# A change to a kernel

A Trainium2 kernel in Tile for eight cores. Each change is traced through the code before it is run; then its result is given, and at the end why.

## The inputs

From the reference program:

~~~python
kernel_name = 'mk_seq_preln_d1_jaxref_r8_c82277'
_drawn_inputs = setup_float32
def setup_float32(seed: int=0):
    np.random.seed(seed)
    _w = jnp.asarray
    def _L0_attn_setup():
        import jax, jax.numpy as jnp
        import numpy as np
        D_ATT_IN = 128
        NUM_HEADS = 16
        D_Q = 64
        D_V = 64
        D_MODEL = 128
        def _trunc_normal(key, shape, std):
            return jax.random.truncated_normal(key, -3.0, 3.0, shape, dtype=jnp.float32) * std
        key = jax.random.key(0)
        k_x, k_q, k_k, k_v, k_o = jax.random.split(key, 5)
        def init_w(k, out_f, in_f):
            s = np.sqrt(2.0 / (in_f + out_f))
            return _trunc_normal(k, (out_f, in_f), s)
        return {'in_features': jax.random.normal(k_x, (4, 256, D_ATT_IN), dtype=jnp.float32), 'w_q': init_w(k_q, NUM_HEADS * D_Q, D_ATT_IN), 'w_k': init_w(k_k, NUM_HEADS * D_Q, D_ATT_IN), 'w_v': init_w(k_v, NUM_HEADS * D_V, D_ATT_IN), 'w_o': init_w(k_o, D_MODEL, NUM_HEADS * D_V)}
    _L0_attn_in = _L0_attn_setup()
    def _L0_ffn_setup():
        import jax, jax.numpy as jnp
        import numpy as np
        E, K, D, H = (8, 2, 128, 256)
        B, S = (1, 128)
        def _grouped_swiglu(x_sorted, counts, w1, w2, w3):
            if hasattr(jax.lax, 'ragged_dot'):
                gs = counts.astype(jnp.int32)
                h = jax.nn.silu(jax.lax.ragged_dot(x_sorted, w1, gs)) * jax.lax.ragged_dot(x_sorted, w3, gs)
                return jax.lax.ragged_dot(h, w2, gs)
            pos = jnp.arange(x_sorted.shape[0])
            eid = jnp.searchsorted(jnp.cumsum(counts), pos, side='right')
            out = jnp.zeros((x_sorted.shape[0], w2.shape[-1]), x_sorted.dtype)
            for e in range(w1.shape[0]):
                xm = jnp.where((eid == e)[:, None], x_sorted, 0.0)
                he = jax.nn.silu(xm @ w1[e]) * (xm @ w3[e])
                out = out + he @ w2[e]
            return out
        key = jax.random.key(0)
        k0, k1, k2, k3, k4 = jax.random.split(key, 5)
        sD = 1.0 / np.sqrt(D)
        sH = 1.0 / np.sqrt(H)
        return {'hidden_states': jax.random.normal(k0, (B, S, D), jnp.float32), 'gate_w': jax.random.normal(k1, (E, D), jnp.float32) * sD, 'w1': jax.random.normal(k2, (E, D, H), jnp.float32) * sD, 'w2': jax.random.normal(k3, (E, H, D), jnp.float32) * sH, 'w3': jax.random.normal(k4, (E, D, H), jnp.float32) * sD}
    _L0_ffn_in = _L0_ffn_setup()
    _d = {'L0_attn_in_features': _L0_attn_in['in_features'], 'L0_attn_w_q': _L0_attn_in['w_q'], 'L0_attn_w_k': _L0_attn_in['w_k'], 'L0_attn_w_v': _L0_attn_in['w_v'], 'L0_attn_w_o': _L0_attn_in['w_o'], 'L0_ffn_gate_w': _L0_ffn_in['gate_w'], 'L0_ffn_w1': _L0_ffn_in['w1'], 'L0_ffn_w2': _L0_ffn_in['w2'], 'L0_ffn_w3': _L0_ffn_in['w3']}
    _x0 = _d['L0_attn_in_features']
    _d['L0_attn_in_features'] = jax.random.normal(jax.random.fold_in(jax.random.key(0), 1), (4, 1024, 128), dtype=_x0.dtype)
    del _x0
    return _d
def setup_float32(seed=0):
    import zlib
    import numpy as np
    out = dict(_drawn_inputs(seed))
    spreads = {}
    factors = {}
    for name, (base, spread) in spreads.items():
        noise = np.random.default_rng([zlib.crc32(name.encode()), seed]).standard_normal(out[name].shape)
        drawn = base * np.exp(spread * noise) if base else spread * noise
        out[name] = jnp.asarray(drawn.astype(out[name].dtype))
    for name, factor in factors.items():
        out[name] = (out[name] * factor).astype(out[name].dtype)
    return out
def setup_inputs():
    return {k: jnp.asarray(v).astype(jnp.bfloat16) for k, v in setup_float32(0).items()}
~~~

## The kernel

This version passes the check below.

~~~python
from contextlib import ExitStack
import concourse.bass as bass
from concourse import mybir
F32 = mybir.dt.float32
BF16 = mybir.dt.bfloat16
AF = mybir.ActivationFunctionType
OP = mybir.AluOpType
AX = mybir.AxisListType
ET = mybir.EngineType
NEG = -1e30
def input_shard_spec():
    return {"L0_attn_in_features": (("core_a", "core_b"), None, None)}
def kernel(tc, ins, outs):
    nc = tc.nc
    x = ins["L0_attn_in_features"]
    wq, wk, wv, wo = (ins["L0_attn_w_" + c] for c in "qkvo")
    gw, w1, w2, w3 = (ins["L0_ffn_" + c] for c in ("gate_w", "w1", "w2", "w3"))
    out = outs[0]
    act = nc.scalar.activation
    mm = nc.tensor.matmul
    vec, pool = nc.vector, nc.gpsimd
    with ExitStack() as es:
        cp = es.enter_context(tc.sbuf_pool(name="const", bufs=1))
        wp = es.enter_context(tc.sbuf_pool(name="work", bufs=10))
        psM = es.enter_context(tc.psum_pool(name="psM", bufs=1))
        psO = es.enter_context(tc.psum_pool(name="psO", bufs=2))
        psE = es.enter_context(tc.psum_pool(name="psE", bufs=3))
        psS = es.enter_context(tc.psum_pool(name="psS", bufs=2))
        xall = cp.tile([128, 4, 2, 128], BF16, name="xall")
        xr = x[0].rearrange("(t p r) d -> p t r d", t=4, r=2)
        wqs = cp.tile([128, 8, 128], BF16, name="wqs")
        wks = cp.tile([128, 8, 128], BF16, name="wks")
        wvs = cp.tile([128, 8, 128], BF16, name="wvs")
        wos = cp.tile([128, 128, 8], BF16, name="wos")
        gws = cp.tile([128, 128], BF16, name="gws")
        w1s = cp.tile([128, 8, 128, 2], BF16, name="w1s")
        w3s = cp.tile([128, 8, 128, 2], BF16, name="w3s")
        w2s = cp.tile([128, 8, 2, 128], BF16, name="w2s")
        xq = cp.tile([128, 4, 128], BF16, name="xq")
        xn = cp.tile([128, 8, 128], BF16, name="xn")
        xnT = cp.tile([128, 8, 128], BF16, name="xnT")
        A = cp.tile([128, 128], BF16, name="A")
        B = cp.tile([128, 128], BF16, name="B")
        woT = cp.tile([128, 8, 128], BF16, name="woT")
        gwT = cp.tile([128, 8], BF16, name="gwT")
        QT = cp.tile([128, 4, 128], BF16, name="QT")
        V = cp.tile([128, 8, 132], BF16, name="V")
        eps = cp.tile([128, 1], F32, name="eps")
        mhalf = cp.tile([128, 2], F32, name="mhalf")
        zero = cp.tile([128, 512], BF16, name="zero")
        ident = cp.tile([128, 128], BF16, name="ident")
        maskS = cp.tile([128, 2, 128], BF16, name="maskS")
        maskT = cp.tile([128, 2, 128], BF16, name="maskT")
        x1 = cp.tile([128, 4, 128], F32, name="x1")
        xn2 = cp.tile([128, 4, 128], BF16, name="xn2")
        xn2T = cp.tile([128, 4, 128], BF16, name="xn2T")
        wr = cp.tile([128, 4, 8], BF16, name="wr")
        rsm = cp.tile([128, 4], F32, name="rsm")
        every = cp.tile([128, 4, 8, 128], BF16, name="every")
        def bank(pl, tag, shape, dt=F32):
            return pl.tile(shape, dt, name=tag)
        def dummy(n, ap):
            for _ in range(n):
                mm(ap, zero[:, 0:128], zero[:], start=True, stop=True, skip_group_check=True)
        nc.scalar.preload_act_table_set("natural_log_exp_and_others")
        nc.sync.dma_start(out=xall[:, 0:2], in_=xr[:, 0:2])
        nc.scalar.dma_start(out=xall[:, 2:4], in_=xr[:, 2:4])
        nc.sync.dma_start(out=wks[:], in_=wk.rearrange("(p c) i -> p c i", c=8))
        nc.scalar.dma_start(out=wqs[:], in_=wq.rearrange("(p c) i -> p c i", c=8))
        nc.sync.dma_start(out=wos[:], in_=wo.rearrange("m (p c) -> m p c", c=8))
        nc.sync.dma_start(out=wvs[:], in_=wv.rearrange("(p c) i -> p c i", c=8))
        vec.memset(zero[:], 0.0)
        vec.memset(eps[:], 1e-5)
        vec.memset(V[:, :, 128:129], 1.0)
        vec.memset(gws[:], 0.0)
        nc.sync.dma_start(out=gws[0:8, :], in_=gw[:, :])
        nc.sync.dma_start(out=w1s[:], in_=w1.rearrange("e d (p c) -> d e p c", c=2))
        nc.sync.dma_start(out=w3s[:], in_=w3.rearrange("e d (p c) -> d e p c", c=2))
        nc.sync.dma_start(out=w2s[:], in_=w2.rearrange("e (p c) d -> p e c d", c=2))
        group = [list(range(8))]
        cc = es.enter_context(tc.collective(replica_groups=group, shared_outs=[every[:]], sems=4))
        xblk = [xall[:, j // 2, j % 2] for j in range(8)]
        with tc.manual_schedule(engines={ET.PE, ET.Activation, ET.DVE, ET.Pool}):
            h_ac = nc.scalar.snap(nc.scalar.partition_id() % 2, min_val=0, max_val=1)
            pool.memset(ident[:], 0.0)
            pool.affine_select(
                out=ident[:], in_=ident[:], compare_op=OP.not_equal, fill=1.0, base=0, pattern=[[-1, 128]], channel_multiplier=1
            )
            h_pl = pool.snap(pool.partition_id() % 2, min_val=0, max_val=1)
            mwS = cp.tile([128, 129], BF16, name="mwS")
            mwT = cp.tile([128, 129], BF16, name="mwT")
            pool.memset(mwS[:], 0.0)
            pool.affine_select(
                out=mwS[:], in_=mwS[:], compare_op=OP.is_ge, fill=NEG, base=0, pattern=[[-1, 129]], channel_multiplier=1
            )
            pool.memset(mwT[:], 0.0)
            pool.affine_select(
                out=mwT[:], in_=mwT[:], compare_op=OP.is_ge, fill=NEG, base=-1, pattern=[[1, 129]], channel_multiplier=-1
            )
            pool.tensor_copy(maskS[:, 0], mwS[:, 0:128])
            pool.tensor_copy(maskS[:, 1], mwS[:, bass.ds(1 - h_pl, 128)])
            pool.tensor_copy(maskT[:, 0], mwT[:, 1:129])
            pool.tensor_copy(maskT[:, 1], mwT[:, bass.ds(h_pl, 128)])
            pool.memset(mhalf[:], -0.5)
            st1 = cp.tile([128, 8, 6], F32, name="st1")
            mv1 = cp.tile([128, 8, 2], F32, name="mv1")
            ls1 = cp.tile([128, 8], F32, name="ls1")
            rs1 = cp.tile([128, 8], F32, name="rs1")
            def stats(js):
                for j in js:
                    vec.bn_stats(out=st1[:, j], in_=xblk[j])
            def aggr(js):
                for j in js:
                    vec.bn_aggr(out=mv1[:, j], in_=st1[:, j])
            def rstd(hf):
                c = slice(4 * hf, 4 * hf + 4)
                act(ls1[:, c], mv1[:, c, 1], AF.Ln, bias=eps[:])
                act(rs1[:, c], ls1[:, c], AF.Exp, scale=-0.5)
            nm1 = cp.tile([128, 8], F32, name="nm1")
            def shift(hf):
                c = slice(4 * hf, 4 * hf + 4)
                vec.scalar_tensor_tensor(nm1[:, c], mv1[:, c, 0], -1.0, rs1[:, c], OP.mult, OP.mult)
            def norm(e, js):
                for j in js:
                    e.tensor_scalar(xn[:, j], xblk[j], rs1[:, j : j + 1], nm1[:, j : j + 1], OP.mult, OP.add)
            a_ps = bank(psO, "o", [128, 128])
            wt0 = bank(psO, "o", [128, 512])
            dummy(9, wt0[:])
            stats(range(0, 4))
            aggr(range(0, 4))
            rstd(0)
            stats(range(4, 7))
            shift(0)
            norm(pool, (3,))
            norm(vec, (0, 1))
            act(xn[:, 2], xblk[2], AF.Identity, scale=rs1[:, 2:3], bias=nm1[:, 2:3])
            stats((7,))
            aggr(range(4, 8))
            for c in range(8):
                mm(a_ps[:], wqs[:, c], wks[:, c], start=c == 0, stop=c == 7)
            act(A[:], a_ps[:], AF.Copy, scale=1.0 / 32.0)
            t0 = bank(psM, "m", [128, 4, 128], BF16)
            for j in (0, 1, 2, 3):
                nc.tensor.transpose(t0[:, j], xn[:, j], ident[:])
            vec.tensor_copy(xnT[:, 0:4], t0[:])
            rstd(1)
            q0 = bank(psE, "e", [128, 2, 2, 128])
            mm(q0[:].rearrange("d t r q -> d (t r q)"), A[:], xnT[:, 0:4], start=True, stop=True)
            def q_copy(hf, q):
                nc.scalar.copy(
                    QT[:, 2 * hf : 2 * hf + 2], q[:, :, bass.ds(h_ac, 1), :].rearrange("d t a q -> d t (a q)")
                )
            q_copy(0, q0)
            shift(1)
            norm(pool, (7,))
            norm(vec, (4, 5, 6))
            pool.tensor_copy(xq[:], xall[:, :, bass.ds(h_pl, 1), :].rearrange("p t a d -> p t (a d)"))
            def scores(t, b):
                nk = 2 * t + 2
                n = min(4, nk - b)
                last = b + n == nk
                s = bank(psS, "s", [128, 4, 128])
                mm(s[:, 0:n], QT[:, t], xnT[:, b : b + n], start=True, stop=not last)
                if last:
                    mm(s[:, n - 2 : n], ident[:], maskS[:], start=False, stop=True)
                return s
            mx = cp.tile([128, 4, 4], F32, name="mx")
            ngm = cp.tile([128, 4], BF16, name="ngm")
            def rowmax(t, b, s, j0=0, n=None):
                n = n or min(4, 2 * t + 2 - b)
                i = b // 4 if n == 4 or t == 2 else (b + j0) // 2
                dst = mx[:, t, i : i + 1] if t >= 2 else ngm[:, t : t + 1]
                vec.tensor_reduce(dst, s[:, j0 : j0 + n].rearrange("q j k -> q (j k)"), AX.X, OP.max, negate=True)
            def rowmin(t, n):
                vec.tensor_reduce(ngm[:, t : t + 1], mx[:, t, 0:n], AX.X, OP.min)
            def scores_t(t, b):
                nk = 2 * t + 2
                n = min(4, nk - b)
                st = bank(psE, "e", [128, 4, 128])
                for j in range(n):
                    mm(st[:, j], xnT[:, b + j], QT[:, t], start=j == 0, stop=False, skip_group_check=True)
                if b + n == nk:
                    mm(st[:, n - 2 : n], ident[:], maskT[:], start=False, stop=False, skip_group_check=True)
                return st
            def sub_max(t, b, st):
                n = min(4, 2 * t + 2 - b)
                mm(
                    st[:, 0:n],
                    ngm[:, t : t + 1].to_broadcast([128, 128]),
                    ident[:].unsqueeze(1).to_broadcast([128, n, 128]),
                    start=False,
                    stop=True,
                    skip_group_check=True,
                )
            pts = [cp.tile([128, 2 * t + 2, 128], BF16, name="pt%d" % t) for t in range(4)]
            def probs(t, b, st):
                n = min(4, 2 * t + 2 - b)
                act(pts[t][:, b : b + n], st[:, 0:n], AF.Exp)
            def attend(t):
                nk = 2 * t + 2
                o = bank(psO, "o", [128, 129])
                for j in range(nk):
                    mm(o[:], pts[t][:, j], V[:, j, 0:129], start=j == 0, stop=j == nk - 1)
                return o
            rds = [cp.tile([128, 1], F32, name="rd%d" % t) for t in range(4)]
            def denom(t, o):
                vec.reciprocal(rds[t][:], o[:, 128:129])
            def residual(t, o):
                vec.scalar_tensor_tensor(x1[:, t], o[:, 0:128], rds[t][:], xq[:, t], OP.mult, OP.add)
            def values(j0):
                v = bank(psM, "m", [128, 4, 128])
                for j in range(4):
                    mm(v[:, j], xnT[:, j0 + j], B[:], start=j == 0, stop=j == 3, skip_group_check=True)
                nc.scalar.copy(V[:, j0 : j0 + 4, 0:128], v[:])
            wa_ps = bank(psM, "m", [128, 4, 128], BF16)
            for c in range(4):
                nc.tensor.transpose(wa_ps[:, c], wos[:, :, c], ident[:])
            wb_ps = bank(psO, "o", [128, 4, 128], BF16)
            for c in range(4):
                nc.tensor.transpose(wb_ps[:, c], wos[:, :, 4 + c], ident[:])
            s0 = scores(0, 0)
            vec.tensor_copy(woT[:, 0:4], wa_ps[:])
            nc.scalar.copy(woT[:, 4:8], wb_ps[:])
            t1 = bank(psO, "o", [128, 4, 128], BF16)
            for j in range(4):
                nc.tensor.transpose(t1[:, j], xn[:, 4 + j], ident[:])
            s1 = scores(1, 0)
            rowmax(0, 0, s0)
            vec.tensor_copy(xnT[:, 4:8], t1[:])
            rowmax(1, 0, s1)
            b_ps = bank(psO, "o", [128, 128])
            for c in range(8):
                mm(b_ps[:], wvs[:, c], woT[:, c], start=c == 0, stop=c == 7)
            nc.scalar.copy(B[:], b_ps[:])
            q1 = bank(psE, "e", [128, 2, 2, 128])
            mm(q1[:].rearrange("d t r q -> d (t r q)"), A[:], xnT[:, 4:8], start=True, stop=True)
            q_copy(1, q1)
            st0 = scores_t(0, 0)
            sub_max(0, 0, st0)
            probs(0, 0, st0)
            g_ps = bank(psO, "o", [128, 128], BF16)
            nc.tensor.transpose(g_ps[:], gws[:], ident[:])
            vec.tensor_copy(gwT[:], g_ps[:, 0:8])
            s2a = scores(2, 0)
            rowmax(2, 0, s2a)
            values(0)
            s2b = scores(2, 4)
            rowmax(2, 4, s2b)
            st1_ = scores_t(1, 0)
            sub_max(1, 0, st1_)
            probs(1, 0, st1_)
            s3a = scores(3, 0)
            o0 = attend(0)
            rowmin(2, 2)
            denom(0, o0)
            rowmax(3, 0, s3a, 0, 2)
            residual(0, o0)
            st2a = scores_t(2, 0)
            sub_max(2, 0, st2a)
            st2b = scores_t(2, 4)
            sub_max(2, 4, st2b)
            probs(2, 0, st2a)
            probs(2, 4, st2b)
            s3b = scores(3, 4)
            st2 = cp.tile([128, 4, 6], F32, name="st2")
            mv2 = cp.tile([128, 4, 2], F32, name="mv2")
            rs2 = cp.tile([128, 4], F32, name="rs2")
            def ln2_stat(t):
                vec.bn_stats(out=st2[:, t], in_=x1[:, t])
            def ln2_aggr(t):
                vec.bn_aggr(out=mv2[:, t], in_=st2[:, t])
            def ln2_rstd(t0, n):
                c = slice(t0, t0 + n)
                if t0 == 0:
                    act(rs2[:, c], mv2[:, c, 1], AF.Ln, bias=eps[:])
                    act(rs2[:, c], rs2[:, c], AF.Exp, scale=-0.5)
                else:
                    pool.tensor_scalar(rs2[:, c], mv2[:, c, 1], 1e-5, None, OP.add)
                    pool.tensor_tensor(rs2[:, c], rs2[:, c], mhalf[:, 0:n], OP.pow)
            def ln2_apply(t0, n):
                for t in range(t0, t0 + n):
                    vec.tensor_scalar(xn2[:, t], x1[:, t], mv2[:, t, 0:1], rs2[:, t : t + 1], OP.subtract, OP.mult)
            def ln2_turn(t0, n, copy):
                tt = bank(psM, "m", [128, n, 128], BF16)
                for u in range(n):
                    nc.tensor.transpose(tt[:, u], xn2[:, t0 + u], ident[:])
                copy(xn2T[:, t0 : t0 + n], tt[:])
            def logits(t0, n):
                l = bank(psM, "m", [128, n, 8])
                for u in range(n):
                    mm(l[:, u], xn2T[:, t0 + u], gwT[:], start=u == 0, stop=u == n - 1, skip_group_check=True)
                return l
            top = cp.tile([128, 4, 8], F32, name="top")
            df = cp.tile([128, 4, 8], F32, name="df")
            sl = cp.tile([128, 4, 8], F32, name="sl")
            th = cp.tile([128, 4, 8], F32, name="th")
            dn = cp.tile([128, 4, 8], F32, name="dn")
            ex = cp.tile([128, 4, 8], F32, name="ex")
            def route_max(t0, n, l):
                for u in range(n):
                    vec.max(out=top[:, t0 + u], in_=l[:, u])
            def route_cmp(t0, n, l):
                c = slice(t0, t0 + n)
                vec.tensor_tensor(df[:, c], l[:], top[:, c, 0:1].to_broadcast([128, n, 8]), OP.subtract)
                vec.tensor_tensor(sl[:, c], l[:], top[:, c, 1:2].to_broadcast([128, n, 8]), OP.is_ge)
            def route_a(t0, n, l):
                route_max(t0, n, l)
                route_cmp(t0, n, l)
            def route_exp(t0, n):
                c = slice(t0, t0 + n)
                if t0 == 0:
                    act(ex[:, c], df[:, c], AF.Exp)
                else:
                    act(th[:, c], df[:, c], AF.Tanh, scale=0.5)
                    act(dn[:, c], th[:, c], AF.Copy, scale=-1.0, bias=1.0)
            def route_b(t0, n):
                c = slice(t0, t0 + n)
                if t0 == 0:
                    vec.tensor_tensor(wr[:, c], ex[:, c], sl[:, c], OP.mult)
                    return
                vec.reciprocal(dn[:, c], dn[:, c])
                pool.tensor_scalar(th[:, c], th[:, c], 1.0, None, OP.add)
                pool.tensor_tensor(ex[:, c], th[:, c], dn[:, c], OP.mult)
                pool.tensor_tensor(wr[:, c], ex[:, c], sl[:, c], OP.mult)
            def route_sum(hf):
                c = slice(2 * hf, 2 * hf + 2)
                vec.tensor_reduce(rsm[:, c], ex[:, c], AX.X, OP.add)
                vec.reciprocal(rsm[:, c], rsm[:, c])
            dg = [cp.tile([128, 8, 128], BF16, name="dg%d" % t) for t in range(4)]
            xw = [cp.tile([128, 8, 128], BF16, name="xw%d" % t) for t in range(4)]
            def diag(t, e0, e1, e):
                n = e1 - e0
                e.tensor_tensor(
                    dg[t][:, e0:e1],
                    ident[:].unsqueeze(1).to_broadcast([128, n, 128]),
                    wr[:, t, e0:e1].unsqueeze(2).to_broadcast([128, n, 128]),
                    OP.mult,
                )
            def weigh(t, e0, e1, copy, pre=0, where=(psE, "e")):
                ps = bank(*where, [128, 4, 128])
                dummy(pre, ps[:].rearrange("p e q -> p (e q)"))
                n = e1 - e0
                mm(ps[:, 0:n], xn2[:, t], dg[t][:, e0:e1], start=True, stop=True)
                copy(xw[t][:, e0:e1], ps[:, 0:n])
            rowmax(3, 0, s3a, 2, 2)
            ln2_stat(0)
            rowmax(3, 4, s3b, 0, 2)
            ln2_aggr(0)
            ln2_rstd(0, 1)
            rowmax(3, 4, s3b, 2, 2)
            rowmin(3, 4)
            o1 = attend(1)
            denom(1, o1)
            ln2_apply(0, 1)
            values(4)
            st3a = scores_t(3, 0)
            st3b = scores_t(3, 4)
            sub_max(3, 0, st3a)
            sub_max(3, 4, st3b)
            probs(3, 0, st3a)
            probs(3, 4, st3b)
            residual(1, o1)
            ln2_turn(0, 1, vec.tensor_copy)
            ln2_stat(1)
            o2 = attend(2)
            l0 = logits(0, 1)
            route_max(0, 1, l0)
            denom(2, o2)
            route_cmp(0, 1, l0)
            route_exp(0, 1)
            nc.scalar.preload_act_table_set("silu_and_others")
            ln2_aggr(1)
            ln2_rstd(1, 1)
            residual(2, o2)
            route_b(0, 1)
            o3 = attend(3)
            denom(3, o3)
            def up(t, k, ws, rhs, pl, tag):
                h = bank(pl, tag, [128, 2, 2, 128])
                for e in range(2):
                    for c in range(2):
                        mm(
                            h[:, e, c],
                            ws[:, 2 * k + e, :, c],
                            rhs(2 * k + e),
                            start=e == 0 and c == 0,
                            stop=e == 1 and c == 1,
                            skip_group_check=True,
                        )
                return h
            def up1(t, k):
                h = up(t, k, w1s, lambda e: xn2T[:, t], psE, "e")
                s = wp.tile([128, 2, 2, 128], BF16, name="s")
                act(s[:], h[:], AF.Silu)
                return s
            def up3(t, k):
                return up(t, k, w3s, lambda e: xw[t][:, e], psS, "s")
            def gate(h, s):
                g = wp.tile([128, 2, 2, 128], BF16, name="g")
                vec.tensor_tensor(g[:], h[:], s[:], OP.mult)
                return g
            def down(y, k, g):
                for e in range(2):
                    for c in range(2):
                        mm(
                            y[:],
                            g[:, e, c],
                            w2s[:, 2 * k + e, c],
                            start=k == 0 and e == 0 and c == 0,
                            stop=k == 3 and e == 1 and c == 1,
                        )
            outv = out.rearrange("b (t p hh) d -> t p b (hh d)", t=4, hh=2)
            def finish(t, y):
                mine = cp.tile([128, 128], BF16, name="mine%d" % t)
                if t == 2:
                    yw = cp.tile([128, 128], F32, name="yw")
                    act(yw[:], y[:], AF.Copy, scale=rsm[:, t : t + 1])
                    pool.tensor_tensor(mine[:], yw[:], x1[:, t], OP.add)
                else:
                    vec.scalar_tensor_tensor(mine[:], y[:], rsm[:, t : t + 1], x1[:, t], OP.mult, OP.add)
                inc = cc.remote_dma_broadcast_einops(
                    every[:, t], mine[:], remote_sem=cc.sems[t], repeat="R p f -> S p R f"
                )
                cc.wait_inc(cc.sems[t], inc, acquire=[every[:, t]])
                nc.sync.dma_start(out=outv[t], in_=every[:, t].rearrange("p (b hh) d -> p b (hh d)", hh=2))
            state = {}
            def route2():
                route_a(2, 2, logits(2, 2))
                route_exp(2, 2)
            def route2b():
                route_b(2, 2)
                diag(2, 0, 4, pool)
                diag(2, 4, 8, pool)
                diag(3, 0, 4, pool)
                diag(3, 4, 8, pool)
            def spread(t, e0, where):
                ps = bank(*where, [128, 2, 128])
                for i in range(2):
                    e = e0 + i
                    mm(
                        ps[:, i],
                        wr[:, t, e : e + 1].to_broadcast([128, 128]),
                        ident[:],
                        start=i == 0,
                        stop=i == 1,
                        skip_group_check=True,
                    )
                vec.tensor_tensor(
                    xw[t][:, e0 : e0 + 2], ps[:], xn2T[:, t].unsqueeze(1).to_broadcast([128, 2, 128]), OP.mult
                )
            steps = [(t, k) for t in range(4) for k in range(4)]
            ss, gs, ys = {}, {}, {}
            sc = nc.scalar.copy
            M = (psM, "m")
            ss[0] = up1(*steps[0])
            spread(0, 0, (psS, "s"))
            diag(0, 4, 8, pool)
            residual(3, o3)
            ss[1] = up1(*steps[1])
            spread(0, 2, (psS, "s"))
            ln2_apply(1, 1)
            ln2_stat(2)
            ss[2] = up1(*steps[2])
            def first():
                ln2_stat(3)
                ln2_aggr(2)
                ln2_aggr(3)
                ln2_rstd(2, 2)
            def second():
                ln2_turn(1, 1, sc)
            def third():
                l1 = logits(1, 1)
                route_a(1, 1, l1)
                route_exp(1, 1)
            def fourth():
                ln2_apply(2, 2)
            def fifth():
                route_b(1, 1)
                diag(1, 0, 4, pool)
                diag(1, 4, 8, pool)
            between = {0: [second], 1: [third], 2: [fifth], 3: [fourth]}
            lead = {0: 4, 1: 5, 2: 7, 3: 8}
            hooks = {
                0: [first],
                1: [lambda: weigh(0, 4, 8, sc, where=M)],
                3: [lambda: ln2_turn(2, 2, sc), lambda: weigh(1, 0, 4, sc, where=M)],
                4: [lambda: weigh(1, 4, 8, sc, where=M)],
                5: [lambda: route_sum(0)],
                7: [lambda: weigh(2, 0, 4, sc, where=M)],
                8: [lambda: weigh(2, 4, 8, sc, where=M), lambda: route_sum(1)],
                10: [lambda: weigh(3, 0, 4, sc, where=M)],
                11: [lambda: weigh(3, 4, 8, sc, where=M)],
            }
            post = {3: [route2], 4: [route2b]}
            nxt = 3
            for i in range(len(steps) + 2):
                if i < len(steps):
                    t, k = steps[i]
                    h = up3(t, k)
                    for f in between.get(i, ()):
                        f()
                    gs[i] = gate(h, ss.pop(i))
                for f in hooks.get(i, ()):
                    f()
                while nxt < min(len(steps), lead.get(i, i + 5)):
                    ss[nxt] = up1(*steps[nxt])
                    nxt += 1
                if i >= 2:
                    t, k = steps[i - 2]
                    if k == 0:
                        ys[t] = bank(psO, "o", [128, 128])
                    down(ys[t], k, gs.pop(i - 2))
                    if k == 3:
                        finish(t, ys[t])
                for f in post.get(i, ()):
                    f()
~~~

## The check

Each version is built for the chip and then run in the instruction-level simulator with its race detector on. The run must end, and the outputs must be finite and agree with the reference within bounds. A version can fail by a data race, a semaphore race, a deadlock, NaN or inf, wrong values, a read of memory that it has not written, or a refusal by the build. The simulator fills memory that was never written with NaN and refuses most reads of bytes that still belong to an earlier tile. Tile gives a tile its slot at its first write; tiles of one tag take their slots in the order in which the code first writes them, while other ready work may be reordered; a deadlock over slots is found when the kernel is built.

## Change 1, to the kernel above

~~~diff
--- before.py
+++ after.py
@@ -22,9 +22,9 @@
     with ExitStack() as es:
         cp = es.enter_context(tc.sbuf_pool(name="const", bufs=1))
         wp = es.enter_context(tc.sbuf_pool(name="work", bufs=10))
-        psM = es.enter_context(tc.psum_pool(name="psM", bufs=1))
+        psM = es.enter_context(tc.psum_pool(name="psM", bufs=2))
         psO = es.enter_context(tc.psum_pool(name="psO", bufs=2))
-        psE = es.enter_context(tc.psum_pool(name="psE", bufs=3))
+        psE = es.enter_context(tc.psum_pool(name="psE", bufs=2))
         psS = es.enter_context(tc.psum_pool(name="psS", bufs=2))
         xall = cp.tile([128, 4, 2, 128], BF16, name="xall")
         xr = x[0].rearrange("(t p r) d -> p t r d", t=4, r=2)
@@ -320,8 +320,11 @@
                     return
                 vec.reciprocal(dn[:, c], dn[:, c])
                 pool.tensor_scalar(th[:, c], th[:, c], 1.0, None, OP.add)
+                pool.tensor_tensor(sl[:, c], th[:, c], sl[:, c], OP.mult)
+                pool.tensor_tensor(wr[:, c], sl[:, c], dn[:, c], OP.mult)
+            def route_ex(t0, n):
+                c = slice(t0, t0 + n)
                 pool.tensor_tensor(ex[:, c], th[:, c], dn[:, c], OP.mult)
-                pool.tensor_tensor(wr[:, c], ex[:, c], sl[:, c], OP.mult)
             def route_sum(hf):
                 c = slice(2 * hf, 2 * hf + 2)
                 vec.tensor_reduce(rsm[:, c], ex[:, c], AX.X, OP.add)
@@ -424,15 +427,6 @@
                 cc.wait_inc(cc.sems[t], inc, acquire=[every[:, t]])
                 nc.sync.dma_start(out=outv[t], in_=every[:, t].rearrange("p (b hh) d -> p b (hh d)", hh=2))
             state = {}
-            def route2():
-                route_a(2, 2, logits(2, 2))
-                route_exp(2, 2)
-            def route2b():
-                route_b(2, 2)
-                diag(2, 0, 4, pool)
-                diag(2, 4, 8, pool)
-                diag(3, 0, 4, pool)
-                diag(3, 4, 8, pool)
             def spread(t, e0, where):
                 ps = bank(*where, [128, 2, 128])
                 for i in range(2):
@@ -452,47 +446,60 @@
             ss, gs, ys = {}, {}, {}
             sc = nc.scalar.copy
             M = (psM, "m")
+            S = (psS, "s")
             ss[0] = up1(*steps[0])
-            spread(0, 0, (psS, "s"))
+            spread(0, 0, S)
             diag(0, 4, 8, pool)
-            residual(3, o3)
             ss[1] = up1(*steps[1])
-            spread(0, 2, (psS, "s"))
+            spread(0, 2, S)
             ln2_apply(1, 1)
-            ln2_stat(2)
-            ss[2] = up1(*steps[2])
-            def first():
+            def route1():
+                weigh(0, 4, 8, sc, where=M)
+                l1 = logits(1, 1)
+                route_max(1, 1, l1)
+                ln2_stat(2)
+                route_cmp(1, 1, l1)
+                route_exp(1, 1)
+            def route1b():
+                route_b(1, 1)
                 ln2_stat(3)
                 ln2_aggr(2)
                 ln2_aggr(3)
                 ln2_rstd(2, 2)
-            def second():
-                ln2_turn(1, 1, sc)
-            def third():
-                l1 = logits(1, 1)
-                route_a(1, 1, l1)
-                route_exp(1, 1)
-            def fourth():
-                ln2_apply(2, 2)
-            def fifth():
-                route_b(1, 1)
-                diag(1, 0, 4, pool)
                 diag(1, 4, 8, pool)
-            between = {0: [second], 1: [third], 2: [fifth], 3: [fourth]}
-            lead = {0: 4, 1: 5, 2: 7, 3: 8}
+                route_ex(1, 1)
+            def spread1():
+                spread(1, 0, M)
+                spread(1, 2, M)
+            def turn2():
+                ln2_turn(2, 2, sc)
+                weigh(1, 4, 8, sc, where=M)
+            def route2():
+                route_a(2, 2, logits(2, 2))
+                route_exp(2, 2)
+            def route2b():
+                route_b(2, 2)
+                diag(2, 4, 8, pool)
+                route_ex(2, 2)
+                diag(3, 0, 4, pool)
+                diag(3, 4, 8, pool)
+            def spread2():
+                spread(2, 0, M)
+                spread(2, 2, M)
+            between = {0: [lambda: ln2_turn(1, 1, sc)], 1: [route1], 3: [spread1]}
+            lead = {0: 3, 1: 4, 2: 6, 3: 7}
             hooks = {
-                0: [first],
-                1: [lambda: weigh(0, 4, 8, sc, where=M)],
-                3: [lambda: ln2_turn(2, 2, sc), lambda: weigh(1, 0, 4, sc, where=M)],
-                4: [lambda: weigh(1, 4, 8, sc, where=M)],
-                5: [lambda: route_sum(0)],
-                7: [lambda: weigh(2, 0, 4, sc, where=M)],
+                0: [lambda: residual(3, o3)],
+                1: [route1b],
+                3: [lambda: ln2_apply(2, 2)],
+                4: [turn2],
+                6: [lambda: route_sum(0), spread2],
                 8: [lambda: weigh(2, 4, 8, sc, where=M), lambda: route_sum(1)],
                 10: [lambda: weigh(3, 0, 4, sc, where=M)],
                 11: [lambda: weigh(3, 4, 8, sc, where=M)],
             }
-            post = {3: [route2], 4: [route2b]}
-            nxt = 3
+            post = {4: [route2], 5: [route2b]}
+            nxt = 2
             for i in range(len(steps) + 2):
                 if i < len(steps):
                     t, k = steps[i]
@@ -502,7 +509,7 @@
                     gs[i] = gate(h, ss.pop(i))
                 for f in hooks.get(i, ()):
                     f()
-                while nxt < min(len(steps), lead.get(i, i + 5)):
+                while nxt < min(len(steps), lead.get(i, i + 4)):
                     ss[nxt] = up1(*steps[nxt])
                     nxt += 1
                 if i >= 2:
~~~

### Trace

1. The diff, hunk by hunk.
- Pools: `psM` goes from `bufs=1` to 2 and `psE` from 3 to 2 (tags "m" and "e").
- `route_b`: for t0 > 0, `sl` is overwritten with `th*sl`, then `wr = sl*dn`. The write of `ex` moves into the new `route_ex`.
- Old `route2` and `route2b` are removed at their first place and defined again lower down.
- Prologue: `residual(3, o3)`, `ln2_stat(2)` and the third `up1` leave it. `S` names `(psS, "s")`.
- `first` to `fifth` become `route1`, `route1b`, `spread1`, `turn2`, `route2`, `route2b` and `spread2`. They touch `xw`, `dg`, `wr`, `ex`, `xn2T` and tag "m".
- `between`, `lead`, `hooks` and `post` are rebuilt. `route_sum(0)` goes from key 5 to key 6, `nxt` starts at 2, and the default lead becomes `i + 4`.

2. PSUM size. The old pools take 1+2+3+2 = 8 banks and the new ones 2+2+2+2 = 8. Each tile is at most 2 KiB per partition: `[128, 4, 128]` F32 is 512 words, one bank. The Trainium skill's PSUM page gives 8 banks per partition, so the pools fit exactly.

3. Tag "e" with two slots. The first writes come in the order q0, q1, st0, st1_, st2a, st2b, st3a, st3b, then the `up1` tiles. Can st2a and st2b, both live, block anything? st2a takes st0's slot after `probs(0, 0, st0)`, and st2b takes st1_'s after `probs(1, 0, st1_)`. Both reads are written earlier. st3a and st3b wait for `probs(2, 0, st2a)` and `probs(2, 4, st2b)`, also earlier in the code. Each `up1` tile is read by its own `act(s[:], h[:], AF.Silu)` immediately. No cycle here.

4. Tag "m" with two slots. Each user (`t0`, `wa_ps`, `values`, `ln2_turn`, `logits`, `weigh`, `spread`) writes its tile and is followed by its readers before the second next tile is opened. In `route1` the order is the weigh tile, its `sc` copy, then l1, read by `route_max` and `route_cmp`. In `spread1` two tiles are opened and each is read by its own `vec.tensor_tensor`. No later tile has to precede a reader of an earlier one, so this closes.

5. Tag "o" after moving `residual(3, o3)`. o2 is released by `residual(2, o2)` in the prologue, so `ys[0]` at i = 2 can take that slot. o3 stays until `hooks[0]`, and `ys[1]` opens at i = 6. On DVE, `gate(0)` now stands before `residual(3, o3)`. It needs `up3(0, 0)`, whose `xw[0]` half came from `spread(0, 0, S)`. Nothing in that chain waits for o3's release.

6. The new `route_b` arithmetic. Before: `ex = th*dn` and `wr = ex*sl`. After: `sl = th*sl`, `wr = sl*dn`. The product is the same apart from rounding. `route_ex` still reads `th` after its `+1.0` and `dn` after its reciprocal, and neither is overwritten between. All Pool operands are SBUF tiles, which respects the rule that GpSimd has no PSUM access. `sl` has no later reader that expects the 0/1 mask. Values hold.

7. The t = 1 chain by hand.
- i = 0: `between[0]` turns `xn2[:, 1]`, which the prologue's `ln2_apply(1, 1)` wrote. `hooks[0]` runs `residual(3, o3)`.
- i = 1: `route1` fills `xw[0][:, 4:8]`, needed at step 2, then runs `logits(1, 1)`, the maximum, the comparison and the tanh. `route1b` makes `wr[:, 1]`, `dg[1][:, 4:8]` and `ex[:, 1]`. Its `ln2_stat(3)` follows `residual(3, o3)`.
- i = 3: `spread1` fills `xw[1][:, 0:4]` for steps 4 and 5.
- i = 4: `turn2` weighs 4:8 for steps 6 and 7.

Every expert column is written before its `up3`.

8. The t = 2 and t = 3 chain. `ln2_apply(2, 2)` is at hook 3, after the `ln2_rstd(2, 2)` of hook 1. `turn2` at hook 4 writes `xn2T[:, 2:4]`. `route2` is at post 4 and `route2b` at post 5. `spread2` at hook 6 serves steps 8 and 9, and `weigh(2, 4, 8)` at hook 8 serves step 10. The hooks at 10 and 11 serve steps 12 and 14. These close.

9. The `up1` lead. The prologue makes `ss[0]` and `ss[1]`. At i = 0 the bound 3 gives `ss[2]`; i = 1, bound 4, gives 3; i = 2, bound 6, gives 4 and 5; i = 3, bound 7, gives 6; i = 4, bound 8, gives 7; i = 5, bound 9, gives 8. `ss[8]` is for t = 2 and reads `xn2T[:, 2]`, written at hook 4. No `ss.pop(i)` misses its key. Live "s" and "g" tiles stay below 10.

10. Who writes `rsm` before `finish` reads it? The tile comes from `rsm = cp.tile([128, 4], F32, name="rsm")`. No memset touches it. Its only writers are the two lines of `route_sum`: `vec.tensor_reduce(rsm[:, c], ex[:, c], AX.X, OP.add)` and the reciprocal in place. The new calls are `6: [lambda: route_sum(0), spread2]` and `route_sum(1)` at 8.

The reader is `finish(t, ys[t])`, reached when `steps[i - 2]` has k == 3. For t = 0 that is `steps[3]`, so i = 5. Trip i = 5 by hand: `up3(1, 1)`; nothing in `between`; `gs[5]`; `hooks.get(5, ())` is now empty; `up1` for step 8; `down(ys[0], 3, gs.pop(3))`; then `finish(0, ys[0])`. As t is not 2, it executes `vec.scalar_tensor_tensor(mine[:], y[:], rsm[:, t : t + 1], x1[:, t], OP.mult, OP.add)` and reads `rsm[:, 0:1]`. `route_sum(0)` is issued only on trip 6.

11. Can scheduling repair the order of step 10? The read and the two writes are all on the Vector engine, inside `manual_schedule(engines={ET.PE, ET.Activation, ET.DVE, ET.Pool})`, which lists DVE, so its order is the written one. The Trainium skill's TensorE page gives the VectorE queue as strict FIFO. Dependencies also follow the written order: the later `tensor_reduce` can only be a write after that read. So the scalar for tile 0 is read from bytes nothing has written, on every schedule. In the old table `5: [lambda: route_sum(0)]` ran in the hooks of i = 5, before `finish` on that trip; this gap comes from the moved key.

12. The other `rsm` columns. `finish(1)` is at i = 9, after hook 6. `finish(2)` is at i = 13 and `finish(3)` at i = 17, both after hook 8. Only column 0 is read early, though it is the first access of any kind to `rsm`, so under the rule of slots at first write the tile does not even hold a slot at that point.

13. Weighing. Pools, tags, the `route_b` rewrite, the spreads and the lead all close. One fault is certain: `finish(0, ys[0])` on trip 5 consumes `rsm[:, 0:1]` one trip before its only writer. If the read were let through, NaN fill would carry into `mine0` and the output, but the primary event is a read of never-written memory. The forecast is a failure of that kind, with NaN in an output as the lesser alternative.

Verdict before the run: it reads memory that it has not written, or goes out of bounds (chance of passing: 3 in 100).

### Result

The version read memory that it had not written, or went out of bounds.

~~~text
concourse.bass_interp.WorkerFailure: Worker process crashed during simulation: 1 (exit code 1), 2 (exit code 1), 3 (exit code 1), 4 (exit code 1), 5 (exit code 1), 6 (exit code 1), 7 (exit code 1), 8 (exit code 1)
Worker 1 raised RuntimeError: Attempt to read data for sbuf tensor rsm_140 (id: 34) accessed memory that's uninitialized
(The other workers' errors are in this exception's `raised`, and on stderr.)
~~~

## Trying a fix

Step 10 found this fault. The uninitialized `rsm_140` (id 34), which worker 1 reports, is `rsm`: `finish(0, ys[0])` reads `rsm[:, 0:1]` on trip 5, while `6: [lambda: route_sum(0), spread2]` writes it on trip 6. The sum must return to the hooks of trip 5; `spread2` can stay.

~~~diff
--- before.py
+++ after.py
@@ -494,5 +494,6 @@
                 3: [lambda: ln2_apply(2, 2)],
                 4: [turn2],
-                6: [lambda: route_sum(0), spread2],
+                5: [lambda: route_sum(0)],
+                6: [spread2],
                 8: [lambda: weigh(2, 4, 8, sc, where=M), lambda: route_sum(1)],
                 10: [lambda: weigh(3, 0, 4, sc, where=M)],
~~~

Hooks run before `finish` on a trip, so both `rsm` writes now precede the read. Their inputs exist: `ex[:, 0]` comes from `route_exp(0, 1)` and `ex[:, 1]` from `route_ex(1, 1)` on trip 1. Columns 2 and 3 are written on trip 8, before trips 13 and 17. No bank or slot is added, and `spread2` still follows `route2b`. The remaining risk is a fault beyond the first read, such as rounding near a bound. Chance of passing: 93 in 100.

The patched version passed the check.

The run confirms the cure in the simulator; the patched version was not run on a chip. `route_sum(0)` is back ahead of `finish(0, ys[0])` on trip 5, with its inputs already written. The patch gives up only the move of that call to trip 6 and adds no wait beyond what the data needs; `spread2` keeps its key. `route_sum(1)` at 8 already precedes its readers, so it needs no mending.

## Why change 1 failed

A value read on trip i must be written by an instruction that the code writes earlier, on that trip, on a previous one or before the loop. Dependencies follow the written order, and `manual_schedule` also keeps that order for DVE. Before the change the hooks of trip 5 held the sum, and hooks run ahead of `finish`.

A chip would be harmed: it would scale the first tile's output by whatever bytes lay in that column, and broadcast the result to all cores. That follows from the code; not run.

The trace in hindsight. The forecast was right. Step 10 decided it, with trip 5 run by hand and the empty `hooks.get(5, ())`; step 11 closed the escape through reordering.

Step 5 has a slip that changes nothing: `spread(0, 0, S)` fills two of the eight expert columns of `xw[0]`, a quarter and not a half, and those two are all that `up3(0, 0)` reads.

The patched version bears out the acceptances of steps 2 to 9 under this check: eight banks, the two-slot tags "e" and "m", the later `residual(3, o3)`, the rewritten `route_b` and the shorter lead all stand in it unchanged. The run tested them together, not each alone.

To carry over. When calls move between trip-indexed hook tables of a software-pipelined loop, work out the trip on which each consumer runs (here `finish` for t = 0 at i = 5) and check that the write which each operand needs is issued before it, on that trip or earlier.
